# A change to a kernel

A Trainium2 kernel in raw Bass. Each change is traced through the code before it is run; then its result is given, and at the end why.

## The inputs

From the reference program:

~~~python
kernel_name = 'mk_early_fusion_d1_tok_img768_r4_f15a4a'
~~~

The reference program's inputs, by name, type and shape:

~~~text
x: float32 [64, 3, 224, 224]
txt: float32 [64, 128, 192]
L0_tok_ln_gamma: float32 [3840]
L0_tok_ln_beta: float32 [3840]
L0_tok_W: float32 [3840, 192]
L0_tok_b: float32 [192]
L0_attn_norm_scale: float32 [192]
L0_attn_norm_bias: float32 [192]
L0_attn_W_attn: float32 [192, 576]
L0_attn_b_attn: float32 [576]
L0_attn_W_proj: float32 [192, 192]
L0_attn_b_proj: float32 [192]
L0_attn_sinks: float32 [12]
L0_attn_rezero: float32 [1]
L0_ffn_slots: float32 [64, 192]
L0_ffn_scale: float32 [64]
L0_ffn_fc1_weight: float32 [64, 192, 768]
L0_ffn_fc1_bias: float32 [64, 768]
L0_ffn_fc2_weight: float32 [64, 768, 192]
L0_ffn_fc2_bias: float32 [64, 192]
L0_ffn_norm_weight: float32 [192]
~~~

## The kernel

This version passes the check below. Parts that the changes do not touch are left out, as marked.

~~~python
from contextlib import ExitStack
import concourse.bass as bass
from concourse import mybir
F32 = mybir.dt.float32
BF16 = mybir.dt.bfloat16
ACT = mybir.ActivationFunctionType
ALU = mybir.AluOpType
AX = mybir.AxisListType
B = 64
C = 3
IMG = 224
PATCH = 16
GRID = IMG // PATCH
D = 192
HALF = D // 2
TXT = 128
PATCHES = GRID * GRID
T = PATCHES + TXT
TILE = PATCHES // 2
KP = PATCH * PATCH * 5 * C
ROWS = C * (PATCH + 2)
WIN2 = 9
EPS = 1e-5
NH = 12
HD = D // NH
PAIR = HD // 2
PARTS = 3
K_PART = [0, 0, 0, 1, 1, 2]
Q_PART = [0, 1, 2, 0, 1, 0]
SLOTS = len(K_PART)
SINK_ROW = SLOTS * HD
MAX_ROW = SINK_ROW + PARTS
STACK = MAX_ROW + PARTS
KEYS = T + 1
KTILES = [(0, 128, 0), (128, 128, 127), (256, KEYS - 256, 255)]
QTILES = [(0, 68), (68, 128), (196, 128)]
TTILES = [(0, TILE), (TILE, TILE), (2 * TILE, TXT)]
GROUPS = [(TILE, 0, 2), (TXT, 2, 3)]
STRIP = 32
EMBED_AT = [0, 5, 1, 0, 2, 0, 0, 0, 1, 0, 0, 4,
            1, 1, 1, 1, 1, 0, 0, 0, 0, 0, 0, 0]
EXPC = 295
MASKED = -1e30
NS = 64
F = 768
FC = F // 128
SE = 2
PACKS = 3
LOW, HIGH = 4, 8
MID = HIGH * PAIR
GROUP = 4
SC, BK4, BK5, BK6, BK7 = 0, 4, 5, 6, 7
def early_fusion_kernel(nc, x, txt, gamma, beta, W, bias, nscale, nbias, Wa, ba, Wproj, bp, sinks, rezero, slots, scale,
                        fc1, b1, fc2, b2, nw, ident_c, causal_c, cos_c, sin_c, mult_c, out):
    himg = nc.dram_tensor("residual_image", (B // GROUP, TILE, GROUP, 2, D), F32, kind="Internal").ap()
    htxt = nc.dram_tensor("residual_text", (B // GROUP, TXT, GROUP, D), F32, kind="Internal").ap()
    cscr = nc.dram_tensor("combine_weights", (B // GROUP, 2, NS, GROUP // 2, T), F32, kind="Internal").ap()
    oscr = nc.dram_tensor("expert_outputs", (B, NS, D), F32, kind="Internal").ap()
    with ExitStack() as ctx:
        def sb(name, shape, dt=F32, c=ctx):
            return c.enter_context(nc.sbuf_tensor(name, shape, dt))
        ps = ctx.enter_context(nc.psum_tensor("ps", [128, 8, 512], F32))
        ident = sb("ident", [128, 128])
        y_all = sb("y_all", [128, 2, NS, B])
        with ExitStack() as layers:
            window_w = sb("window_w", [2 * ROWS, WIN2, D + 1], F32, layers)
            hb = sb("hb", [128, D], F32, layers)
            wqk = sb("wqk", [HALF + 1, 2, PACKS, 128], F32, layers)
            wv = sb("wv", [HALF + 1, 2, D], F32, layers)
            wp = sb("wp", [HALF + 1, 2, D], F32, layers)
            nwb = sb("nwb", [128, D], F32, layers)
            slots_t = sb("slots_t", [HALF, 2, NS], F32, layers)
            sink_p = sb("sink_p", [1, PARTS, NH], BF16, layers)
            ident_b = sb("ident_b", [128, 128], BF16, layers)
            causal = sb("causal", [128, 128], BF16, layers)
            late = sb("late", [128, KEYS], F32, layers)
            cos_t = sb("cos_t", [128, 2, T], F32, layers)
            sin_t = sb("sin_t", [128, 2, T], F32, layers)
            with ExitStack() as work:
                def tmp(name, shape, dt=F32):
                    return work.enter_context(nc.sbuf_tensor(name, shape, dt))
                xw = tmp("xw", [2 * ROWS, GRID, IMG])
# ... lines 83 to 124 left out
                RUN = PATCH * 5 * C
                LEAD = 5 * C
                TAPS = 11 * LEAD
                EDGE = [1, 0, 2, 1, 1]
                MOVED = [0, 0, 0, 1, 2]
# ... lines 130 to 149 left out
                class Signal:
                    def __init__(self, name, per):
                        self.sem, self.per = work.enter_context(nc.semaphore(name)), per
                    def wait(self, engine, batch, k=None, apart=False):
                        k = self.per if k is None else k
                        if isinstance(batch, int):
                            if batch < 0:
                                return
                            if batch >= B:
                                batch, k = B - 1, self.per
                        if apart:
                            engine.wait_ge(prepared, 1)
                        engine.wait_ge(self.sem, batch * self.per + k)
# ... lines 163 to 199 left out
                def sems(*names):
                    return (work.enter_context(nc.semaphore(n)) for n in names)
# ... lines 202 to 210 left out
                def vector_row(v):
                    return v.rearrange("(o d) -> o d", o=1)
                def load_shift(engine, n):
                    src = W.rearrange("(r q s c) d -> s c r q d", r=PATCH, s=5, c=C)[n]
                    lo, hi, dr = {3: (0, PATCH - 1, 1), 4: (1, PATCH, -1)}.get(n, (0, PATCH, 0))
                    for copy, k, q0, nq in ((0, EDGE[n], 0, WIN2 - EDGE[n]), (1, 0, WIN2 - EDGE[n], PATCH - WIN2 + EDGE[n])):
                        rows = spread[n][copy:2 * ROWS:2]
                        for c in range(C):
                            engine.dma_start(rows[C * lo + c:C * (hi - 1) + c + 1:C, k:k + nq], src[c, lo + dr:hi + dr, q0:q0 + nq]
                                             ).then_inc(w_in[n], 16)
                        if n >= 3:
                            at, r = (C * PATCH, 0) if n == 3 else (C * PATCH + C, PATCH - 1)
                            engine.dma_start(rows[at:at + C, k:k + nq], src[:, r, q0:q0 + nq]).then_inc(w_in[n], 16)
                W_PIECES = [6, 6, 6, 8, 8]
                def load_taps(engine, dst, src, signal):
                    n = TAPS - 2 * LEAD - 2
                    for copy, j, first in ((0, 2 * LEAD, 0), (1, 0, 7 * LEAD)):
                        for v, (lo, hi, dr) in enumerate(((0, PATCH, 0), (0, PATCH - 1, 1), (1, PATCH, -1))):
                            engine.dma_start(dst[copy:2 * ROWS:2][C * lo:C * hi, v, j:j + n],
                                             bass.AP(src.tensor, src.offset + RUN * (lo + dr) + first, [[RUN, hi - lo], [1, C], [1, n]])
                                             ).then_inc(signal, 16)
                        for v, at, r in ((1, C * PATCH, 0), (2, C * PATCH + C, PATCH - 1)):
                            engine.dma_start(dst[copy:2 * ROWS:2][at:at + C, v, j:j + n],
                                             bass.AP(src.tensor, src.offset + RUN * r + first, [[1, C], [1, n]])
                                             ).then_inc(signal, 16)
                TAP_PIECES = 10
                def packs(e):
                    low, high = D, D + LOW * HD
                    return ((slice(0, D), NH, e, slice(0, HALF), 0.25), (slice(low, high), LOW, e, slice(HALF, 128), 1.0),
                            (slice(high, 2 * D), HIGH, 2, slice(MID * e, MID * (e + 1)), 1.0))
                def tap(t, n, q):
                    j = LEAD * (q - EDGE[n] + 2) + C * n
                    return t[:, MOVED[n], j:j + 1]
                def run(step, engine):
                    for b in range(-3, B + 1):
                        step(b, b % 2)
                def has(batch):
                    return not isinstance(batch, int) or 0 <= batch < B
                block = work.enter_context(nc.Block())
                @block.sync
                def _(sp):
                    def one(t):
                        return t if isinstance(t, slice) else bass.ds(t, 1)
# ... lines 254 to 266 left out
                    def stack(b, i, p):
                        for slot in range(SLOTS):
                            for e in range(SE):
                                rows = slice(SLOTS * PAIR * e + slot, SLOTS * PAIR * (e + 1), SLOTS)
                                if Q_PART[slot] == p:
                                    sp.dma_start(qst[i][rows], part[p][0:HALF, e]).then_inc(stack_in.sem, 16)
                                if K_PART[slot] == p:
                                    sp.dma_start(kst[i][rows, 0:LOW, 1:KEYS], part[p][HALF:128, e]).then_inc(stack_in.sem, 16)
                            if K_PART[slot] == p:
                                sp.dma_start(kst[i][slot:SINK_ROW:SLOTS, LOW:NH, 1:KEYS], part[p][:, 2]).then_inc(stack_in.sem, 16)
                    def prepare():
                        sp.wait_ge(cleared, 1)
                        load_shift(sp, 0)
                        sp.wait_ge(pool_cleared, 1)
                        load_taps(sp, gains, gamma, gains_in)
                        for n in (1, 2):
                            sp.wait_ge(cleared, n + 1)
                            load_shift(sp, n)
                        sp.wait_ge(image_cleared, 1)
                    def place_rows():
                        sp.wait_ge(prepared, 1)
                        sp.wait_ge(pool_prepared, 1)
                        sp.wait_ge(bias_rows, 1)
                        sp.dma_start(wqk[HALF:HALF + 1, 0], brow).then_inc(placed, 16)
                        sp.dma_start(wv[HALF:HALF + 1, 0], bvrow).then_inc(placed, 16)
                        for i in range(2):
                            sp.dma_start(kst[i][SINK_ROW:MAX_ROW, :, 0:1], sink_p[:],
                                         allow_slow_non_contiguous=True).then_inc(placed, 16)
                    def step(b, i):
                        if has(b + 3):
# ... lines 297 to 299 left out
                        if has(b):
                            xhat_ready.wait(sp, b)
                            h1_ready.wait(sp, b - 1, apart=True)
                            sp.dma_start(h_held[:], h_new[i][:]).then_inc(held.sem, 16)
                        if has(b + 1):
                            stack_in.wait(sp, b)
                            st_mm.wait(sp, b - 1)
                            p1_ready.wait(sp, b + 1)
                            stack(b + 1, 1 - i, 0)
# ... lines 309 to 335 left out
                def _(pe):
                    def embed(b, n):
                        if n == 0:
                            xp_ready.wait(pe, b)
                            h1_ready.wait(pe, b - 3)
                        half, q = divmod(n, WIN2)
                        if b == 0 and half == 0:
                            pe.wait_ge(window_done, q + 1)
                        mm = pe.matmul(ps[0:TILE, BK7, half * (D + 1):(half + 1) * (D + 1)],
                                       xp[:, q, TILE * half:TILE * (half + 1)], window_w[:, q, :],
                                       start=(q == 0), stop=(q == WIN2 - 1))
                        if n == 2 * WIN2 - 1:
                            mm.then_inc(embed_mm.sem, 1)
# ... lines 349 to 361 left out
                    def square_sums(b):
                        strips_ready.wait(pe, b)
                        for half in range(2):
                            col = 2 * (D + 1) + half
                            mm = pe.matmul(ps[0:TILE, BK7, col:col + 1], strips[:, TILE * half:TILE * (half + 1)],
                                           per_strip[:], start=True, stop=True)
                        mm.then_inc(squares_mm.sem, 1)
# ... lines 369 to 382 left out
                    def scores_t(b, i, h):
                        bank = SC + 2 * (h % 2)
                        if h in (0, NH // 2):
                            max_in[h // (NH // 2)].wait(pe, b)
                        if h < 2:
                            max_ready.wait(pe, b, NH - 1 + h)
                        else:
                            exp_ready.wait(pe, b, h - 1)
                        k0, k1, k2 = (kst[i][0:STACK, h, 128 * k:128 * (k + 1)] for k in range(3))
                        q = qst[i][0:STACK, h]
                        n0 = T - EXPC
                        c1, c2 = n0, n0 + T - KTILES[1][2]
                        pe.matmul(ps[:, bank, 0:EXPC], k0, q[:, 0:EXPC], start=True, stop=False)
                        pe.matmul(ps[:, bank, 0:127], causal[:], ident_b[:, 1:128], start=False, stop=True)
                        pe.matmul(ps[:, bank + 1, 0:n0], k0, q[:, EXPC:T], start=True, stop=True)
                        pe.matmul(ps[:, bank + 1, c1:c2], k1, q[:, KTILES[1][2]:T], start=True, stop=False)
                        pe.matmul(ps[:, bank + 1, c1:c1 + 128], causal[:], ident_b[:], start=False, stop=True)
                        pe.matmul(ps[:, bank + 1, c2:EXPC], k2, q[:, KTILES[2][2]:T], start=True, stop=False)
                        pe.matmul(ps[:, bank + 1, c2:EXPC], causal[:], ident_b[:, 0:EXPC - c2], start=False,
                                  stop=True).then_inc(st_mm.sem, 1)
                    def values(b, i, g, k):
                        if k == 0:
                            exp_ready.wait(pe, b, 4 * g + 4)
                            if g == 0:
                                v_ready.wait(pe, b)
                                de_ready.wait(pe, b - 1)
                            else:
                                pv_ready.wait(pe, b, g)
                        _, nk, q0 = KTILES[k]
                        col = sum(T - KTILES[n][2] for n in range(k))
                        for s in range(4):
                            h = 4 * g + s
                            mm = pe.matmul(ps[STRIP * s:STRIP * (s + 1), BK6, q0:T], vaug[i][0:nk, k, h, :],
                                           prob[0:nk, h % 8, col:col + T - q0], start=(k == 0), stop=(k == 2),
                                           skip_group_check=True)
                        if k == 2:
                            mm.then_inc(pv_mm.sem, 1)
                    def token_values(b, tiles):
                        for t in tiles:
                            k0, nk, _ = KTILES[t]
                            for c in range(2):
                                k = HALF + 1 - c
                                mm = pe.matmul(ps[0:nk, (BK6, BK6, BK4)[t], D * (t % 2):D * (t % 2) + D],
                                               xt[0:k, c, k0:k0 + nk], wv[0:k, c, :], start=(c == 0), stop=(c == 1))
                            if t == 2:
                                mm.then_inc(v_mm.sem, 1)
                    def turn(dst_banks, src, n_src=None):
                        for c in range(2):
                            for t, (t0, nt) in enumerate(TTILES):
                                mm = pe.transpose(ps[0:HALF, dst_banks[c], t0:t0 + nt],
                                                  src[0:nt, t, HALF * c:HALF * (c + 1)], ident[0:nt, 0:nt])
                        return mm
                    def maxima(b, g):
                        for q, (q0, nq) in enumerate(QTILES):
                            mm = pe.transpose(ps[0:PARTS * NH // 2, (BK6, BK5)[g], :].bitcast(BF16)[:, q0:q0 + nq],
                                              mpart[g][0:nq, q].rearrange("p a h -> p (a h)"), ident_b[0:nq, 0:nq])
                        mm.then_inc(mt_mm.sem, 1)
                    def prepare():
                        pe.wait_ge(attn_in, 16 * 4)
                        for bank, lo, hi in ((2, 0, 512), (3, 512, 3 * D)):
                            for c in range(2):
                                mm = pe.matmul(ps[0:1, bank, 0:hi - lo], nb[:, c:c + 1], wa[:, c, lo:hi], start=(c == 0),
                                               stop=(c == 1))
                        mm.then_inc(bias_mm, 1)
                        pe.wait_ge(offsets_in, 16 * TAP_PIECES)
                        for n in range(5):
                            pe.wait_ge(w_in[n], 16 * W_PIECES[n])
                            for q in range(WIN2):
                                mm = pe.matmul(ps[:, 0, 0:D], tap(offsets, n, q).broadcast_to((2 * ROWS, 128)), spread[n][:, q],
                                               start=(n == 0 and q == 0), stop=(n == 4 and q == WIN2 - 1))
                            if n == 0:
                                mm.then_inc(first_read, 1)
                        mm.then_inc(offset_mm, 1)
                        pe.wait_ge(slot_ready, 1)
                        pe.wait_ge(slot_in, 16 * 3)
                        for c in range(2):
                            mm = pe.transpose(ps[0:HALF, BK5, NS * c:NS * (c + 1)], sl[:, HALF * c:HALF * (c + 1)],
                                              ident[0:NS, 0:NS])
                        mm.then_inc(slot_mm, 1)
                        pe.wait_ge(pool_cleared, 4)
                        for q in range(WIN2):
                            pe.wait_ge(window_sum, q + 1)
                            mm = pe.matmul(ps[0:2 * ROWS, 1, 0:D], minus, window_w[:, q, 0:D], start=(q == 0), stop=(q == WIN2 - 1))
                        mm.then_inc(mean_mm, 1)
                        pe.wait_ge(prepared, 1)
                        pe.wait_ge(pool_prepared, 1)
                    def step(b, i):
                        moe, att, mid, front = has(b - 1), has(b), has(b + 1), has(b + 2)
                        todo = list(range(2 * WIN2)) if front else []
                        for h in range(NH):
# ... lines 473 to 499 left out
                            if att and h == 8:
                                v_ready.wait(pe, b + 1, apart=True)
                                mpart_ready.wait(pe, b, 1)
                                maxima(b, 0)
                            if moe and h == 10:
                                mt_ready[0].wait(pe, b, apart=True)
                                l_scaled.wait(pe, b - 1)
                                for t, (t0, nt) in enumerate(TTILES):
                                    mm = pe.transpose(ps[0:NS, BK6, t0:t0 + nt], logit[0:nt, t, :], ident[0:nt, 0:nt])
                                mm.then_inc(lt_mm.sem, 1)
                        for h in range(NH):
# ... lines 511 to 517 left out
                            if att and h == 2:
                                l_scaled.wait(pe, b - 1, apart=True)
                                mpart_ready.wait(pe, b, 2)
                                maxima(b, 1)
                            if att and h in (5, 6, 7, 9, 10, 11):
                                values(b, i, h // 4 - 1, (h - 1) % 4)
                            if moe and h == 6:
                                zt_ready.wait(pe, b - 1, apart=True)
                                c_ready.wait(pe, b - 1)
                                for t, (t0, nt) in enumerate(TTILES):
                                    mm = pe.transpose(ps[0:NS, BK4, t0:t0 + nt], lexp[0:nt, t, :], ident[0:nt, 0:nt])
                                mm.then_inc(ct_mm.sem, 1)
                            if moe and h == 8:
                                ct_ready.wait(pe, b - 1, apart=True)
                                dn_ready.wait(pe, b - 1)
                                for t, (t0, nt) in enumerate(TTILES):
# ... lines 534 to 550 left out
                        def project(g):
# ... lines 552 to 556 left out
                            if g != 1:
                                exp_ready.wait(pe, b, NH - 1 + g // 2)
                            for c in range(2):
                                k = HALF + 1 - c
# ... lines 561 to 601 left out
                def _(act):
                    def fn(out_, in_, f, **kw):
                        return nc.scalar.activation(out_, in_, f, **kw)
                    def split(b, which, done):
                        src, dst, need = ((rot, part[0], rot_ready), (rest, part[1], rest_ready))[which]
                        for w, wave in enumerate(waves):
                            need.wait(act, b, w + 1)
                            if w == 0:
                                stack_in.wait(act, b - 1)
                            fn(dst[:, wave], src[:, wave], ACT.Copy).then_inc(done.sem, 1)
                    def store_maxima(b, i, g):
                        mt_ready[g].wait(act, b)
                        st_mm.wait(act, b - 2)
                        act.dma_start(qst[i][MAX_ROW:STACK, NH // 2 * g:NH // 2 * (g + 1), :], mt[g][:]
                            ).then_inc(max_in[g].sem, 16)
                    def prepare():
                        for dst, src in ((wa, Wa.rearrange("(c p) n -> p c n", c=2)), (bar, vector_row(ba))):
                            act.dma_start(dst, src).then_inc(attn_in, 16)
                        for dst, src in ((ns, nscale), (nb, nbias)):
                            act.dma_start(dst[:], src.rearrange("(c p) -> p c", c=2),
                                          allow_slow_non_contiguous=True).then_inc(attn_in, 16)
                        for dst, src in ((sl, slots), (scl[:], scale.rearrange("(s o) -> s o", o=1)), (ident[:], ident_c)):
                            act.dma_start(dst, src).then_inc(slot_in, 16)
                        act.wait_ge(pool_cleared, 1)
                        load_taps(act, offsets, beta, offsets_in)
                        for n in (3, 4):
                            act.wait_ge(pool_cleared, n - 1)
                            load_shift(act, n)
                        for copy in range(2):
                            mult_rows = mult_c[ROWS * copy:ROWS * (copy + 1)]
                            act.dma_start(mult_s[copy:2 * ROWS:2][0:C * PATCH], mult_rows[0:C * PATCH].rearrange("(c r) q -> r c q", c=C)
                                          ).then_inc(mult_in, 16)
                            act.dma_start(mult_s[copy:2 * ROWS:2][C * PATCH:ROWS], mult_rows[C * PATCH:ROWS]).then_inc(mult_in, 16)
                        for dst, src in (
                                (causal_f, causal_c), (sink_r[:], vector_row(sinks)),
                                (rz[:], vector_row(rezero).broadcast_to((HALF + 1, 1))),
                                (wp[0:HALF], Wproj.rearrange("(c p) n -> p c n", c=2)), (wp[HALF:HALF + 1, 0, :], vector_row(bp)),
                                (biasb, vector_row(bias).broadcast_to((128, D))), (nwb[:], vector_row(nw).broadcast_to((128, D))),
                                (cos_t[0:HALF, 0], cos_c), (sin_t[0:HALF, 0], sin_c)):
                            act.dma_start(dst, src).then_inc(const_in, 16)
                        for table, src in ((cos_t, cos_c), (sin_t, sin_c)):
                            by_heads = src.rearrange("(i h) t -> i h t", h=NH)
                            act.dma_start(table[HALF:128, 0], by_heads[:, 0:LOW]).then_inc(const_in, 16)
                            for e in range(SE):
                                act.dma_start(table[MID * e:MID * (e + 1), 1], by_heads[:, 0:HIGH]).then_inc(const_in, 16)
                        act.wait_ge(bias_added, 1)
                        for c in range(2):
                            fn(wa[:, c, :], wa[:, c, :], ACT.Copy, scale=ns[:, c:c + 1])
                        act.drain()
                        for e in range(SE):
                            for cols, heads, pack, at, factor in packs(e):
                                for c in range(2):
                                    src = wa[:, c, cols].rearrange("p (h i e) -> p i h e", h=heads, e=SE)[:, :, :, e]
                                    fn(wqk[0:HALF, c, pack, at].rearrange("p (i h) -> p i h", h=heads), src, ACT.Copy, scale=factor)
                        fn(wv[0:HALF], wa[:, :, 2 * D:3 * D], ACT.Copy).then_inc(qkv_scaled, 1)
                        act.wait_ge(prepared, 1)
                        act.wait_ge(pool_prepared, 1)
                    def step(b, i):
# ... lines 660 to 712 left out
                        for h in range(NH):
                            if att:
                                st_mm.wait(act, b, h + 1)
                                if h >= 8:
                                    pv_mm.wait(act, b, 1)
                                elif h % 4 == 0:
                                    pv_mm.wait(act, b - 1)
                                fn(prob[:, h % 8, :].rearrange("p (a q) -> p a q", a=2),
                                   ps[:, SC + 2 * (h % 2):SC + 2 * (h % 2) + 2, 0:EXPC], ACT.Exp).then_inc(exp_ready.sem, 1)
                            if att and h == 3:
                                store_maxima(b, i, 1)
                            if moe and h == 6:
                                ct_mm.wait(act, b - 1)
                                c_out.wait(act, b - 2)
                                fn(comb[:], ps[0:NS, BK4, 0:T], ACT.Copy).then_inc(ct_ready.sem, 1)
# ... lines 728 to 751 left out
                    def heads_out(b, g):
                        pv_mm.wait(act, b, g + 1)
                        if g == 0:
                            yr_mm.wait(act, b - 1)
                        fn(yraw[:, g, :], ps[:, BK6, 0:T], ACT.Copy).then_inc(pv_ready.sem, 1)
                    prepare()
                    run(step, act)
                @block.vector
                def _(dve):
                    def norm_stats(src, bnt, mv):
                        for t, (_, nt) in enumerate(TTILES):
                            dve.bn_stats(bnt[0:nt, t, :], src[0:nt, t, :])
                        dve.drain()
                        for t, (_, nt) in enumerate(TTILES):
                            last = dve.bn_aggr(mv[0:nt, t, :], bnt[0:nt, t, :])
                        return last
                    def prepare():
                        for n in range(3):
                            dve.memset(spread[n], 0.0).then_inc(cleared, 1)
                        dve.memset(xw[:], 0.0)
                        dve.drain().then_inc(image_cleared, 1)
                        dve.memset(kst[0][SINK_ROW:128], 1.0)
                        dve.memset(kst[0][0:SINK_ROW, :, KEYS:3 * 128], 0.0)
                        dve.memset(kst[0][0:SINK_ROW, :, 0:1], 0.0)
                        for t in (*vaug, xt, *h_new, mv1, mv2, negmax, zss, stat1):
                            dve.memset(t[:], 0.0)
                        dve.memset(neg_half[:], -0.5)
                        dve.memset(kinds[:], 1.0)
                        dve.memset(eps[:], EPS)
                        dve.memset(zero[:], 0.0)
                        dve.memset(per_strip[:], 1.0 / STRIP)
                        for t in (lmax, lsum, mrest, rstd2):
                            dve.memset(t[:], 1.0)
                        dve.drain()
                        for i in range(2):
                            dve.memset(vaug[i][:, :, :, HD:HD + 1], 1.0)
                        dve.memset(kst[0][SINK_ROW:MAX_ROW], 0.0)
                        for j in range(2):
                            dve.memset(kinds[NS * j:NS * (j + 1), 1, 1 - j:NS:2], 0.0)
                        dve.memset(xt[HALF:HALF + 1, 0, 1:KEYS], 1.0)
                        dve.drain().then_inc(prepared, 1)
                        dve.wait_ge(slot_in, 16 * 3)
                        dve.tensor_tensor_reduce(out=slsq, in0=sl, in1=sl, scale=1.0, scalar=0.0, op0=ALU.mult,
                                                 op1=ALU.add, accum_out=sn[:]).then_inc(slot_sq, 1)
                        dve.wait_ge(bias_mm, 1)
                        dve.tensor_tensor(bar[:, 0:512], ps[0:1, 2, :], bar[:, 0:512], ALU.add)
                        dve.tensor_tensor(bar[:, 512:3 * D], ps[0:1, 3, 0:3 * D - 512], bar[:, 512:3 * D], ALU.add
                                          ).then_inc(bias_added, 1)
# ... lines 800 to 803 left out
                        dve.drain()
                        dve.tensor_scalar(sl, sl, sn[:, 0:1], scl[:, 0:1], ALU.mult, ALU.mult).then_inc(slot_ready, 1)
                        dve.wait_ge(first_read, 1)
                        dve.wait_ge(gains_in, 16 * TAP_PIECES)
# ... lines 808 to 824 left out
                        dve.wait_ge(const_in, 16 * 15)
                        dve.tensor_scalar(sin_t[MID:128, 1], sin_t[MID:128, 1], -1.0, None, ALU.mult)
                        for e in range(SE):
                            for cols, heads, pack, at, factor in packs(e):
                                src = bar[:, cols].rearrange("p (h i e) -> p i h e", h=heads, e=SE)[:, :, :, e]
                                dve.tensor_scalar(brow[:, pack, at].rearrange("p (i h) -> p i h", h=heads), src, factor, None, ALU.mult)
                        dve.tensor_copy(bvrow, bar[:, 2 * D:3 * D])
                        dve.tensor_copy(sink_p[:, 0], sink_r[:])
                        dve.drain()
                        dve.tensor_tensor(sink_rest[:], sink_r[:], sink_p[:, 0], ALU.subtract)
                        dve.drain()
                        dve.tensor_copy(sink_p[:, 1], sink_rest[:])
                        dve.drain()
                        dve.tensor_tensor(sink_p[:, 2], sink_rest[:], sink_p[:, 1], ALU.subtract).then_inc(bias_rows, 1)
                        dve.wait_ge(offset_mm, 1)
                        dve.tensor_tensor(hb[:], ps[:, 0, 0:D], biasb, ALU.add)
                        dve.tensor_scalar(wp[:, 0, :], wp[:, 0, :], rz[:, 0:1], None, ALU.mult)
                        dve.tensor_scalar(wp[0:HALF, 1, :], wp[0:HALF, 1, :], rz[0:HALF, 0:1], None, ALU.mult)
                        dve.tensor_copy(ident_b[:], ident[:])
                        dve.tensor_copy(causal[:], causal_f)
                        dve.memset(late[:, 0:KEYS - 128], 0.0)
                        dve.tensor_copy(late[:, KEYS - 128:KEYS], causal_f)
                        dve.wait_ge(slot_mm, 1)
                        dve.tensor_copy(slots_t[:], ps[0:HALF, BK5, 0:2 * NS].rearrange("p (c s) -> p c s", c=2))
                        dve.wait_ge(pool_prepared, 1)
                    def step(b, i):
# ... lines 851 to 895 left out
                        if moe:
                            de_ready.wait(dve, b - 1)
                            dve.reciprocal(drec[:], dsum[:])
                            dve.drain()
                            dve.tensor_scalar(dexp[:], dexp[:], drec[:, 0:1], None, ALU.mult).then_inc(dn_ready.sem, 1)
                        if front:
                            embed_mm.wait(dve, b + 2)
# ... lines 903 to 932 left out
                        if moe:
                            ym_mm.wait(dve, b - 1)
                            dve.tensor_tensor(y_all[:, :, :, bass.ds(b - 1, 1)],
                                              ps[:, BK5, 0:2 * NS].rearrange("p (c s o) -> p c s o", c=2, o=1),
                                              kinds[:].unsqueeze(3), ALU.mult).then_inc(ym_ready.sem, 1)
                        if att:
                            for t, (_, nt) in enumerate(TTILES):
# ... lines 940 to 959 left out
                        if att:
# ... lines 961 to 963 left out
                            dve.tensor_tensor(h1[0:TILE, 0:2], ps[0:TILE, BK5, 0:2 * D].rearrange("p (t d) -> p t d", t=2),
                                              h_held[0:TILE, 0:2], ALU.add)
                            dve.tensor_tensor(h1[:, 2], ps[:, BK7, 0:D], h_held[:, 2], ALU.add).then_inc(h1_ready.sem, 1)
                            beta_ready.wait(dve, b - 1, apart=True)
                            dve.drain()
                            norm_stats(h1, bn2, mv2).then_inc(ln2_ready.sem, 1)
# ... lines 970 to 972 left out
                def _(pool):
                    def power(dst, src, e):
                        pool.drain()
                        return pool.tensor_tensor(dst, src, e, ALU.pow)
# ... lines 977 to 989 left out
                    def step(b, i):
# ... lines 991 to 996 left out
                        if moe:
# ... lines 998 to 1003 left out
                            pool.drain()
                            zs_ready.wait(pool, b - 1, apart=True)
                            pool.tensor_tensor(pw[:], zss[:], pw[:], ALU.mult)
                            pool.drain()
                            pool.tensor_scalar(pw[:], pw[:], 1e-10, 0.0, ALU.max, ALU.add)
                            power(pw[:], pw[:], neg_half[:])
                            pool.drain()
                            pool.tensor_tensor(beta_t[:], pw[:], alpha[:], ALU.mult).then_inc(beta_ready.sem, 1)
                        if att:
                            maxima_parts(b, 0)
# ... lines 1014 to 1021 left out
                        if front:
# ... lines 1023 to 1029 left out
                            ln1_ready.wait(pool, b + 2)
                            pool.tensor_tensor(rstd2[:], mv1[:, :, 1], eps[:], ALU.add)
                            power(rstd2[:], rstd2[:], neg_half[:]).then_inc(rstd2_ready.sem, 1)
                            rope_ready.wait(pool, b + 2, 1)
                            pool.tensor_tensor(rot[:, 0], by_cos[:, 0], by_sin[:, 1], ALU.subtract)
                            pool.tensor_tensor(rot[:, 1], by_sin[:, 0], by_cos[:, 1], ALU.add).then_inc(rot_ready.sem, 1)
                            rope_ready.wait(pool, b + 2, 2)
                            pool.tensor_tensor(rot[:, 2], by_cos[:, 2], by_sin[:, 2], ALU.add).then_inc(rot_ready.sem, 1)
                    def prepare():
                        pool.memset(h1[:], 0.0)
                        pool.memset(z[:], 0.0)
                        pool.drain().then_inc(pool_cleared, 1)
                        for n in range(3, 5):
                            pool.memset(spread[n], 0.0).then_inc(pool_cleared, 1)
                        pool.memset(minus, -1.0)
                        pool.memset(half_c[:], 0.5)
                        pool.drain().then_inc(pool_cleared, 1)
                        pool.memset(kst[1][SINK_ROW:128], 1.0)
                        pool.memset(kst[1][0:SINK_ROW, :, KEYS:3 * 128], 0.0)
                        pool.memset(kst[1][0:SINK_ROW, :, 0:1], 0.0)
                        pool.drain()
                        pool.memset(kst[1][SINK_ROW:MAX_ROW], 0.0)
                        pool.wait_ge(slot_sq, 1)
                        pool.tensor_tensor(sn[:], sn[:], half_c[:], ALU.pow).then_inc(slot_norm, 1)
                        for i in range(2):
                            pool.memset(qst[i][SINK_ROW:128], 1.0)
                        pool.memset(yt[HALF:HALF + 1, 0], 1.0)
                        pool.drain().then_inc(pool_prepared, 1)
                        pool.wait_ge(prepared, 1)
                    prepare()
                    run(step, pool)
        with ExitStack() as work:
            def tiles(name, shape, n):
                return [work.enter_context(nc.sbuf_tensor(f"{name}{i}", shape, F32)) for i in range(n)]
            def sems(name, n):
                return [work.enter_context(nc.semaphore(f"{name}{i}")) for i in range(n)]
            PAIRS, NPAIR, FH = 4, NS // 2, F // 2
            w1, w2 = tiles("w1_", [128, 3, F], PAIRS), tiles("w2_", [128, 2, FC * D], PAIRS)
            b1_high = work.enter_context(nc.sbuf_tensor("b1_high", [128, F], BF16))
            b1_low = work.enter_context(nc.sbuf_tensor("b1_low", [NS, F], BF16))
            pick = work.enter_context(nc.sbuf_tensor("pick", [128, NS], BF16))
# ... lines 1071 to 1074 left out
            b1_in, b1_split = (work.enter_context(nc.semaphore(n)) for n in ("b1_in", "b1_split"))
            b2_in, up_mm, gelu_ready, turn_mm, turned, down_mm, pair_ready = (work.enter_context(nc.semaphore(n)) for n in (
                "b2_in", "up_mm", "gelu_ready", "turn_mm", "turned", "down_mm", "pair_ready"))
            BUFS, NGROUP = 4, B // GROUP
            DUO = GROUP // 2
# ... lines 1080 to 1082 left out
            zeroed, mix_mm, summed = (work.enter_context(nc.semaphore(n)) for n in ("ow_zeroed", "mix_mm", "summed"))
# ... lines 1084 to 1087 left out
                def load_up(n):
                    p = n % PAIRS
                    sp.dma_start(w1[p][:, 0:2], fc1[2 * n:2 * n + 2, 0:128].rearrange("j p f -> p j f")).then_inc(w1_in[p], 16)
                    for j in range(2):
                        sp.dma_start(w1[p][NS * j:NS * (j + 1), 2], fc1[2 * n + j, 128:D]).then_inc(w1_in[p], 16)
                def store_pair(n):
                    sp.wait_ge(pair_ready, n + 1)
                    for j in range(2):
                        sp.dma_start(oscr[:, 2 * n + j, :], pair_out[n % PAIRS][B * j:B * (j + 1)]).then_inc(o_out[n % PAIRS], 16)
                def load_group(g):
                    k = g % BUFS
                    sp.dma_start(h_i[k][:], himg[g]).then_inc(in_sem[k], 16)
                    sp.dma_start(h_t[k][:], htxt[g]).then_inc(in_sem[k], 16)
                    for j in range(2):
                        sp.dma_start(cw[k][NS * j:NS * (j + 1)], cscr[g, j]).then_inc(in_sem[k], 16)
                def load_outputs(g):
                    k = g % BUFS
                    for j in range(2):
                        sp.dma_start(ow[k][NS * j:NS * (j + 1), :, j, :], oscr_j[j][DUO * g:DUO * (g + 1)].rearrange(
                            "k s d -> s k d")).then_inc(in_sem[k], 16)
# ... lines 1108 to 1154 left out
                def turn(n):
                    pe.wait_ge(gelu_ready, n + 1)
                    if n >= 1:
                        pe.wait_ge(turned, n)
                    for c in range(FC):
                        mm = pe.transpose(ps[:, 4 + c // 3, 128 * (c % 3):128 * (c % 3 + 1)], hidden[n % 2][:, c:F:FC], ident[:])
                    mm.then_inc(turn_mm, 1)
# ... lines 1162 to 1198 left out
                def load_down(n):
                    p = n % PAIRS
                    act.dma_start(w2[p][:], fc2[2 * n:2 * n + 2].rearrange("j (p c) d -> p j (c d)", c=FC)).then_inc(w2_in[p], 16)
# ... lines 1202 to 1224 left out
            def _(pool):
                for k in range(BUFS):
                    pool.memset(ow[k][:], 0.0)
                pool.drain().then_inc(zeroed, 1)
            @block.vector
            def _(dve):
                def turned_copy(n):
                    dve.wait_ge(turn_mm, n + 1)
                    if n >= 2:
                        dve.wait_ge(down_mm, n - 1)
                    dve.tensor_copy(act_t[n % 2][:].rearrange("p (h c) b -> p h (c b)", h=2), ps[:, 4:6, 0:FH]
                                    ).then_inc(turned, 1)
                def take_out(n):
                    dve.wait_ge(down_mm, n + 1)
                    if n >= PAIRS:
                        dve.wait_ge(o_out[n % PAIRS], 32 * (n // PAIRS))
                    dve.tensor_copy(pair_out[n % PAIRS][:], ps[:, 6 + n % 2, 0:D]).then_inc(pair_ready, 1)
# ... lines 1242 to 1259 left out
                for g in range(NGROUP):
                    k = g % BUFS
                    dve.wait_ge(in_sem[k], 96 * (g // BUFS + 1))
                    for q in range(DUO):
# ... lines 1264 to 1269 left out
                        held_t = h_t[k][:, 2 * q:2 * q + 2]
                        dve.tensor_tensor(held_t, sums[2], held_t, ALU.add).then_inc(summed, 1)
_INS = ['x', 'txt', 'L0_tok_ln_gamma', 'L0_tok_ln_beta', 'L0_tok_W', 'L0_tok_b', 'L0_attn_norm_scale',
        'L0_attn_norm_bias', 'L0_attn_W_attn', 'L0_attn_b_attn', 'L0_attn_W_proj', 'L0_attn_b_proj', 'L0_attn_sinks',
# ... lines 1274 to 1282 left out
    mult = np.zeros((ROWS, 2 * WIN2), np.float32)
# ... lines 1284 to 1289 left out
    mult = np.concatenate([mult[:, :WIN2], mult[:, WIN2:]]) / np.float32(KP)
# ... lines 1291 to 1294 left out
def kernel(**inputs):
# ... lines 1296 to 1300 left out
    for name, a in [(n, inputs[n]) for n in _INS] + list(_constants().items()):
        a = _np.ascontiguousarray(a)
        arrays[f"in_{name}_dram"] = a
        args.append(nc.dram_tensor(f"in_{name}_dram", a.shape, mybir.dt.from_np(a.dtype), kind="ExternalInput").ap())
    args.append(nc.dram_tensor("out_0_dram", (B, T, D), F32, kind="ExternalOutput").ap())
# ... lines 1306 to 1309 left out
~~~

## The check

Each version is built for the chip and then run in the instruction-level simulator with its race detector on. The run must end, and the outputs must be finite and agree with the reference within bounds. A version can fail by a data race, a semaphore race, a deadlock, NaN or inf, wrong values, a read of memory that it has not written, or a refusal by the build. The simulator fills memory that was never written with NaN and refuses most reads of bytes that still belong to an earlier tile.

## Change 1, to the kernel above

~~~diff
--- before.py
+++ after.py
@@ -3,6 +3,8 @@
 from concourse import mybir
 F32 = mybir.dt.float32
 BF16 = mybir.dt.bfloat16
+I16 = mybir.dt.int16
+I32 = mybir.dt.int32
 ACT = mybir.ActivationFunctionType
 ALU = mybir.AluOpType
 AX = mybir.AxisListType
@@ -31,6 +33,12 @@
 SINK_ROW = SLOTS * HD
 MAX_ROW = SINK_ROW + PARTS
 STACK = MAX_ROW + PARTS
+MASK_STEP = 5
+SHRINK = 2.0 ** -80
+RATIO = 46
+KEY_LOW = RATIO - 6
+KEY_TOP = 5 * RATIO - KEY_LOW
+QUERY_TOP = KEY_TOP - 1
 KEYS = T + 1
 KTILES = [(0, 128, 0), (128, 128, 127), (256, KEYS - 256, 255)]
 QTILES = [(0, 68), (68, 128), (196, 128)]
@@ -72,7 +80,8 @@
             slots_t = sb("slots_t", [HALF, 2, NS], F32, layers)
             sink_p = sb("sink_p", [1, PARTS, NH], BF16, layers)
             ident_b = sb("ident_b", [128, 128], BF16, layers)
-            causal = sb("causal", [128, 128], BF16, layers)
+            key_steps = sb("key_steps", [128, 3 * 128], BF16, layers)
+            query_steps = sb("query_steps", [128, 3 * 128], BF16, layers)
             late = sb("late", [128, KEYS], F32, layers)
             cos_t = sb("cos_t", [128, 2, T], F32, layers)
             sin_t = sb("sin_t", [128, 2, T], F32, layers)
@@ -236,7 +245,7 @@
                 TAP_PIECES = 10
                 def packs(e):
                     low, high = D, D + LOW * HD
-                    return ((slice(0, D), NH, e, slice(0, HALF), 0.25), (slice(low, high), LOW, e, slice(HALF, 128), 1.0),
+                    return ((slice(0, D), NH, e, slice(0, HALF), 0.25 * SHRINK), (slice(low, high), LOW, e, slice(HALF, 128), 1.0),
                             (slice(high, 2 * D), HIGH, 2, slice(MID * e, MID * (e + 1)), 1.0))
                 def tap(t, n, q):
                     j = LEAD * (q - EDGE[n] + 2) + C * n
@@ -388,18 +397,17 @@
                             max_ready.wait(pe, b, NH - 1 + h)
                         else:
                             exp_ready.wait(pe, b, h - 1)
-                        k0, k1, k2 = (kst[i][0:STACK, h, 128 * k:128 * (k + 1)] for k in range(3))
-                        q = qst[i][0:STACK, h]
+                        k0, k1, k2 = (kst[i][:, h, 128 * k:128 * (k + 1)] for k in range(3))
+                        q = qst[i][:, h]
+                        d1, d2 = KTILES[1][2], KTILES[2][2]
                         n0 = T - EXPC
-                        c1, c2 = n0, n0 + T - KTILES[1][2]
-                        pe.matmul(ps[:, bank, 0:EXPC], k0, q[:, 0:EXPC], start=True, stop=False)
-                        pe.matmul(ps[:, bank, 0:127], causal[:], ident_b[:, 1:128], start=False, stop=True)
-                        pe.matmul(ps[:, bank + 1, 0:n0], k0, q[:, EXPC:T], start=True, stop=True)
-                        pe.matmul(ps[:, bank + 1, c1:c2], k1, q[:, KTILES[1][2]:T], start=True, stop=False)
-                        pe.matmul(ps[:, bank + 1, c1:c1 + 128], causal[:], ident_b[:], start=False, stop=True)
-                        pe.matmul(ps[:, bank + 1, c2:EXPC], k2, q[:, KTILES[2][2]:T], start=True, stop=False)
-                        pe.matmul(ps[:, bank + 1, c2:EXPC], causal[:], ident_b[:, 0:EXPC - c2], start=False,
-                                  stop=True).then_inc(st_mm.sem, 1)
+                        c1, c2 = n0, n0 + T - d1
+                        pe.matmul(ps[:, bank, 0:d1], k0, q[:, 0:d1], start=True, stop=True)
+                        pe.matmul(ps[:, bank, d1:EXPC], k0[0:STACK], q[0:STACK, d1:EXPC], start=True, stop=True)
+                        pe.matmul(ps[:, bank + 1, 0:n0], k0[0:STACK], q[0:STACK, EXPC:T], start=True, stop=True)
+                        pe.matmul(ps[:, bank + 1, c1 + 128:c2], k1[0:STACK], q[0:STACK, d2:T], start=True, stop=True)
+                        pe.matmul(ps[:, bank + 1, c1:c1 + 128], k1, q[:, d1:d2], start=True, stop=True)
+                        pe.matmul(ps[:, bank + 1, c2:EXPC], k2, q[:, d2:T], start=True, stop=True).then_inc(st_mm.sem, 1)
                     def values(b, i, g, k):
                         if k == 0:
                             exp_ready.wait(pe, b, 4 * g + 4)
@@ -718,7 +726,8 @@
                                 elif h % 4 == 0:
                                     pv_mm.wait(act, b - 1)
                                 fn(prob[:, h % 8, :].rearrange("p (a q) -> p a q", a=2),
-                                   ps[:, SC + 2 * (h % 2):SC + 2 * (h % 2) + 2, 0:EXPC], ACT.Exp).then_inc(exp_ready.sem, 1)
+                                   ps[:, SC + 2 * (h % 2):SC + 2 * (h % 2) + 2, 0:EXPC], ACT.Exp, scale=1.0 / SHRINK
+                                   ).then_inc(exp_ready.sem, 1)
                             if att and h == 3:
                                 store_maxima(b, i, 1)
                             if moe and h == 6:
@@ -770,7 +779,6 @@
                             dve.memset(spread[n], 0.0).then_inc(cleared, 1)
                         dve.memset(xw[:], 0.0)
                         dve.drain().then_inc(image_cleared, 1)
-                        dve.memset(kst[0][SINK_ROW:128], 1.0)
                         dve.memset(kst[0][0:SINK_ROW, :, KEYS:3 * 128], 0.0)
                         dve.memset(kst[0][0:SINK_ROW, :, 0:1], 0.0)
                         for t in (*vaug, xt, *h_new, mv1, mv2, negmax, zss, stat1):
@@ -785,7 +793,6 @@
                         dve.drain()
                         for i in range(2):
                             dve.memset(vaug[i][:, :, :, HD:HD + 1], 1.0)
-                        dve.memset(kst[0][SINK_ROW:MAX_ROW], 0.0)
                         for j in range(2):
                             dve.memset(kinds[NS * j:NS * (j + 1), 1, 1 - j:NS:2], 0.0)
                         dve.memset(xt[HALF:HALF + 1, 0, 1:KEYS], 1.0)
@@ -829,6 +836,8 @@
                                 src = bar[:, cols].rearrange("p (h i e) -> p i h e", h=heads, e=SE)[:, :, :, e]
                                 dve.tensor_scalar(brow[:, pack, at].rearrange("p (i h) -> p i h", h=heads), src, factor, None, ALU.mult)
                         dve.tensor_copy(bvrow, bar[:, 2 * D:3 * D])
+                        dve.tensor_scalar(sink_r[:], sink_r[:], SHRINK, None, ALU.mult)
+                        dve.drain()
                         dve.tensor_copy(sink_p[:, 0], sink_r[:])
                         dve.drain()
                         dve.tensor_tensor(sink_rest[:], sink_r[:], sink_p[:, 0], ALU.subtract)
@@ -841,7 +850,6 @@
                         dve.tensor_scalar(wp[:, 0, :], wp[:, 0, :], rz[:, 0:1], None, ALU.mult)
                         dve.tensor_scalar(wp[0:HALF, 1, :], wp[0:HALF, 1, :], rz[0:HALF, 0:1], None, ALU.mult)
                         dve.tensor_copy(ident_b[:], ident[:])
-                        dve.tensor_copy(causal[:], causal_f)
                         dve.memset(late[:, 0:KEYS - 128], 0.0)
                         dve.tensor_copy(late[:, KEYS - 128:KEYS], causal_f)
                         dve.wait_ge(slot_mm, 1)
@@ -1035,6 +1043,37 @@
                             pool.tensor_tensor(rot[:, 1], by_sin[:, 0], by_cos[:, 1], ALU.add).then_inc(rot_ready.sem, 1)
                             rope_ready.wait(pool, b + 2, 2)
                             pool.tensor_tensor(rot[:, 2], by_cos[:, 2], by_sin[:, 2], ALU.add).then_inc(rot_ready.sem, 1)
+                    def mask_steps():
+                        low = slice(SINK_ROW, 128)
+                        flat = rot[low].rearrange("p g t -> p (g t)")
+                        place, held_in = flat[:, 0:3 * 128], flat[:, 3 * 128:6 * 128]
+                        clipped = yraw[low].rearrange("p g t -> p (g t)")[:, 0:3 * 128]
+                        pool.iota(place.bitcast(I32), [[0, 3], [1, 128]], base=MASK_STEP * (STACK - SINK_ROW),
+                                  channel_multiplier=-MASK_STEP)
+                        pool.drain()
+                        pool.tensor_scalar(held_in, place.bitcast(I32), RATIO * 128.0, -KEY_LOW * 128.0, ALU.mult, ALU.add)
+                        pool.drain()
+                        pool.tensor_scalar(held_in, held_in, KEY_TOP * 128.0, 0.0, ALU.min, ALU.max)
+                        pool.drain()
+                        pool.tensor_scalar(key_steps[low].bitcast(I16), held_in, -32768.0, 0.0, ALU.add, ALU.add)
+                        pool.drain()
+                        pool.tensor_scalar(held_in, place.bitcast(I32), -RATIO * 128.0, QUERY_TOP * 128.0, ALU.mult, ALU.add)
+                        pool.drain()
+                        pool.tensor_scalar(clipped, held_in, QUERY_TOP * 128.0, 1.0, ALU.is_le, ALU.mult)
+                        pool.tensor_scalar(held_in, held_in, 0.0, 0.0, ALU.max, ALU.add)
+                        pool.drain()
+                        pool.tensor_tensor(held_in, held_in, clipped, ALU.mult)
+                        pool.drain()
+                        pool.tensor_scalar(query_steps[low].bitcast(I16), held_in, 0.0, 0.0, ALU.add, ALU.add)
+                        pool.drain()
+                        pool.memset(key_steps[SINK_ROW:STACK], 1.0)
+                        pool.memset(query_steps[SINK_ROW:STACK], 1.0)
+                        pool.drain()
+                        pool.memset(key_steps[SINK_ROW:MAX_ROW], 0.0)
+                        pool.drain()
+                        for i in range(2):
+                            pool.tensor_copy(kst[i][low], key_steps[low].unsqueeze(1).broadcast_to((128 - SINK_ROW, NH, 3 * 128)))
+                            pool.tensor_copy(qst[i][low], query_steps[low, 1:T + 1].unsqueeze(1).broadcast_to((128 - SINK_ROW, NH, T)))
                     def prepare():
                         pool.memset(h1[:], 0.0)
                         pool.memset(z[:], 0.0)
@@ -1044,15 +1083,11 @@
                         pool.memset(minus, -1.0)
                         pool.memset(half_c[:], 0.5)
                         pool.drain().then_inc(pool_cleared, 1)
-                        pool.memset(kst[1][SINK_ROW:128], 1.0)
+                        mask_steps()
                         pool.memset(kst[1][0:SINK_ROW, :, KEYS:3 * 128], 0.0)
                         pool.memset(kst[1][0:SINK_ROW, :, 0:1], 0.0)
-                        pool.drain()
-                        pool.memset(kst[1][SINK_ROW:MAX_ROW], 0.0)
                         pool.wait_ge(slot_sq, 1)
                         pool.tensor_tensor(sn[:], sn[:], half_c[:], ALU.pow).then_inc(slot_norm, 1)
-                        for i in range(2):
-                            pool.memset(qst[i][SINK_ROW:128], 1.0)
                         pool.memset(yt[HALF:HALF + 1, 0], 1.0)
                         pool.drain().then_inc(pool_prepared, 1)
                         pool.wait_ge(prepared, 1)
~~~

### Trace

1. Hunks in order.
 - Names I16 and I32, and constants MASK_STEP=5, SHRINK=2^-80, RATIO=46, KEY_LOW=40, KEY_TOP=190, QUERY_TOP=189.
 - `causal` becomes `key_steps` and `query_steps`, each [128,384] BF16.
 - The query factor in `packs` gains SHRINK.
 - `scores_t` goes from seven matmuls to six. Four of the old ones and two new ones contract 102 or 128 rows, with the mask in rows 102..127.
 - The Exp takes `scale=1.0 / SHRINK`.
 - Vector drops two memsets of kst[0] rows 96..127, scales `sink_r`, and drops the copy into `causal`.
 - Pool gains `mask_steps()`, which uses `rot` and `yraw` rows 96..127 as scratch and fills kst[i] and qst[i] rows 96..127. The old row memsets go.

2. Constants. HD=16 and SLOTS=6, so SINK_ROW=96, MAX_ROW=99, STACK=102. T=324 and KEYS=325. The free rows 102..127 number 26.

3. Does the iota give what the mask needs? Local channel p counts from partition 96, with `base=MASK_STEP * (STACK - SINK_ROW)`=30 and multiplier -5. So place = j+30-5p, j=0..127, repeated three times. With r=p-6, place = j-5r for r=0..25. Every j has exactly one r with j-5r in 0..4 (j=127: r=25, remainder 2). That covers all columns.

4. Are the bit patterns right? Key: (46·place-40)·128, clipped to 0..190·128, minus 32768. As BF16 this is sign set and exponent field v: place ≤0 gives 0 (value -0), then 6, 52, 98, 144, and 190 from place 5 on. The int16 range used is -32768..-8448, which fits. Query: (189-46·place)·128; `is_le` zeroes place <0 and the max zeroes place ≥5, leaving u=189, 143, 97, 51, 5. The largest intermediate is about 157·46·128=924,000, exact in fp32. All mantissas are zero, so every value is a power of two.

5. Product for key place a and query place c in the one live row: exponent 46(a-c)-105 for a in 1..5, with a>5 held at 5.
 - a-c=1: -2^-59, times 2^80 = -2^21, so exp gives 0.
 - a=c: 2^-105, scaled 2^-25, negligible.
 - a<c: below 2^-150, nothing.
 - a=5, c=4: again -2^-59.
 - a≥5, c=0: -2^125, finite in PSUM.

 Masked pairs are exactly a>c, or k>j.

6. Does the -2^125 case produce a NaN? The scale takes it to -2^205, past fp32, hence -Inf inside the Exp. The Trainium skill, in its ScalarE page, says special values are taken after the affine and gives exp of -Inf as 0. What reaches `prob` is 0. No Inf is added to an opposite Inf, since the PSUM sum is finite. Closed.

7. Do key and query columns line up? qst takes `query_steps[low, 1:T + 1]`, so query q has j=(q+1) mod 128.
 - Tile 0: key k is token k-1, masked when k>q+1=j.
 - Tile 1: q=127+m gives j=m; key 128+kk is token 127+kk, masked when kk>m.
 - Tile 2: q=255+m gives j=m, likewise. Pad keys 69..127 always exceed m≤68, and `values` reads only nk=69 rows.

 Correct.

8. Are all columns written? n0=29, c1=29, c2=29+197=226. Bank: 0..127 and 127..295. Bank+1: 0..29, 157..226 (69 columns against q 255..324), 29..157 (128 against 127..255), 226..295 (69). Every one of the 295 columns of each bank has one writer.

9. Does a later `start=True` harm an earlier piece in the same bank? The Trainium skill's PSUM page says it clears status bits over the bank and quadrants, not data. Each piece is now a single matmul with no continuation, so no accumulation can be turned into an overwrite. The final matmul carries the one `st_mm` increment, and matmuls finish in order.

10. Who writes rows 96..127 before use? Pool copies all 32 rows, all heads, into both kst and qst. Before that, key rows 96..98 become 0 and 99..101 become 1, query rows 96..101 become 1, with a drain between each overlapping memset. These match the removed memsets. `place_rows` adds sinks after `prepared` and `pool_prepared`; `store_maxima` runs in step, after ScalarE's waits on both. PE waits on both too. Pool's final `pool.drain().then_inc(pool_prepared, 1)` still follows the copies.

11. kst[0] is now written by two engines in preparation: Vector touches rows 0..95, Pool rows 96..127. They are disjoint. Stacking DMAs write rows below 96.

12. Hazards inside `mask_steps`. Each read-after-write has a drain. One pair lacks one: `clipped` reads `held_in`, and the next instruction rewrites `held_in` in place. Can a write overtake the read? Each Q7 core takes its own 16 partitions and starts the next instruction after finishing its share of the first, and both use the same partitions. So on the chip the read likely comes first; the drain before the multiply covers both outputs.

13. Scratch afterwards. `rot` is next written by Pool in `step`, and `yraw` by ScalarE after `pool_prepared`. Could a preparation view (`minus`, `biasb`, `causal_f`) lie on them? Those declarations are left out, so this stays open without printed evidence of overlap. qst rows are now written before the `slot_sq` wait; `sl` occupies 64 rows, outside 96..127.

14. Scale consistency. Both `wqk` and `brow` take their factors from `packs`, so weight and bias shrink together. `sink_r` is scaled after `const_in`, drained, then split. Rotation and subtraction are linear, so maxima taken from these scores carry the same 2^-80, and the Exp undoes it once. BF16 parts near 2^-80, 2^-88, 2^-96 remain normal. `late` with -1e30 still swamps scores. The lines of `scores` and `maxima_parts` are left out.

15. Operand legality. Pool touches only SBUF; all starts are partition 96. 768 of the 972 `rot` columns are used, and 384 of `yraw`. Bitcasts keep element width. Net space growth is 1,280 bytes per partition; the total cannot be formed.

16. Weighing: mask arithmetic, column alignment, row initialisation and ordering all close. The riskiest new access is the 128-row read of kst/qst, closed by the copies ahead of `pool_prepared`. The residual doubt is unprinted aliasing of `rot` and `yraw`. The forecast is a pass.

Verdict before the run: it passes the check (chance of passing: 80 in 100).

### Result

The version produced NaN or inf.

~~~text
NonfiniteError: dt.float32@ps_set:[[4096, 128], [512, 2], [1, 295]]_scaled_and_biased has 8774 nonfinite elements, 11.618114406779661%
~~~

## Trying a fix

The message names the Exp input, two PSUM banks of 295 columns on 128 partitions, after scaling. In a live mask row the product has exponent 46(a-c)-105, and `scale=1.0 / SHRINK` adds 80. It passes fp32 when a-c is at least 4, which happens only for c=0 or 1. Those are keys k>=j+4 for j mod 5 of 0 or 1: 3051 + 3175 + 2548 over the three key tiles, exactly 8774. `RATIO = 46` sets this off; an exponential of zero does not excuse the infinite input. A repair needs five steps whose scaled top stays finite, one step that still masks, and a negligible tie. Ratio 28 with the tie at -2^-18 gives -2^10 for one step and -2^122 for five. The constants feed both tables, so they are the place.

~~~diff
--- before.py
+++ after.py
@@ -36,8 +36,8 @@
 MASK_STEP = 5
 SHRINK = 2.0 ** -80
-RATIO = 46
+RATIO = 28
 KEY_LOW = RATIO - 6
 KEY_TOP = 5 * RATIO - KEY_LOW
-QUERY_TOP = KEY_TOP - 1
+QUERY_TOP = KEY_LOW + 156
 KEYS = T + 1
 KTILES = [(0, 128, 0), (128, 128, 127), (256, KEYS - 256, 255)]
~~~

Key fields become 6, 34, 62, 90, 118 and query fields 178, 150, 122, 94, 66, so no scaled mask passes 2^122. Query places 5 and 6 stay nonzero, but against a key held at place 5 they give at most a tie, 2^-18. All fields fit int16 and no space is added. The risks are the smaller 1024 mask, the diagonal shift of 2^-18, and unprinted lines such as the aliasing of `rot` and `yraw`. Chance of passing: 85 in 100.

The patched version passed the check.

The run confirms that the scaled values are now finite and the outputs stay within bounds; the patched version was not run on a chip. The patch cures the overflow and keeps the stepped mask. It gives up margin: a one-step mask falls from 2^21 to 2^10, and the diagonal shift rises from 2^-25 to 2^-18. Inputs whose masked scores far exceed the row's maximum remain unproven.

## Why change 1 failed

A finite PSUM value can overflow inside the activation, because the scale is applied before the function. The check fails a version on that intermediate, whatever the function would return. Before the change the Exp took no scale, so a finite PSUM value reached it finite. The lines that fill `causal_c`, likely with `MASKED`, are left out; -1e30 is within fp32.

The ScalarE page of the Trainium skill says that exp of -Inf, taken after the affine, is 0. By that page a chip would get the intended zeros from these elements, so for them the objection shown is the simulator's.

The trace in hindsight. Step 6 went wrong. It reached the fault, "past fp32, hence -Inf inside the Exp", and closed it with "What reaches `prob` is 0". That applied the chip's rule for exp to a run judged by the simulator. The check fails a version by NaN or inf, so an infinity already derived inside an instruction should have led to a forecast of failure, or at least kept the step open. Step 16 then left it out of the weighing.

Step 6 also looked only at the 2^125 case. Applying 2^80 to every difference in step 5 shows that the pairs (5,1) and (4,0) overflow as well.

Step 1 is imprecise on the matmuls: three of the six contract 102 rows (`0:STACK`) and three contract all 128.

To carry over. When a change gives an activation a large scale, multiply the largest magnitude of its input by that scale, add any bias, and compare with the fp32 limit. An infinity before the function counts as a failure in this check, even where the ScalarE page gives a finite result for exp.
